# A change to a kernel

A Trainium2 kernel in raw Bass. Each change is traced through the code before it is run; then its result is given, and at the end why.

## The inputs

From the reference program:

~~~python
kernel_name = 'mk_vit_tower_cls_d1_tok_img1024_r4_1208ae'
~~~

The reference program's inputs, by name, type and shape:

~~~text
x: float32 [8, 64, 256, 4]
cls_tok: float32 [1, 1, 256]
L0_tok_Wq_w: float32 [64, 64]
L0_tok_Wq_b: float32 [64]
L0_tok_Wk_w: float32 [64, 64]
L0_tok_Wk_b: float32 [64]
L0_tok_Wv_w: float32 [64, 64]
L0_tok_Wv_b: float32 [64]
L0_tok_w_bias: float32 [256, 256]
L0_tok_out_w: float32 [256, 256]
L0_tok_out_b: float32 [256]
L0_tok_ln_g: float32 [256]
L0_tok_ln_b: float32 [256]
L0_tok_local_mask: bool [256, 256]
L0_attn_w_qkv: float32 [256, 3072]
L0_attn_reattn_w: float32 [16, 16]
L0_attn_ln_gamma: float32 [16]
L0_attn_ln_beta: float32 [16]
L0_attn_w_out: float32 [1024, 256]
L0_attn_b_out: float32 [256]
L0_ffn_w_gate: float32 [1024, 256]
L0_ffn_w_up: float32 [1024, 256]
L0_ffn_w_down: float32 [256, 1024]
~~~

## The kernel

This version passes the check below. Parts that the changes do not touch are left out, as marked.

~~~python
from contextlib import ExitStack
import concourse.bass as bass
from concourse import mybir
F32 = mybir.dt.float32
BF16 = mybir.dt.bfloat16
U8 = mybir.dt.uint8
U32 = mybir.dt.uint32
ALU = mybir.AluOpType
ACT = mybir.ActivationFunctionType
AX = mybir.AxisListType.X
P = 128
B = 8
T = 256
TT = T // P
M = 256
MC = M // P
# ... lines 17 to 19 left out
HP = H // 2
# ... lines 21 to 28 left out
NO = HP // 2
FI = 1024
# ... lines 31 to 35 left out
QMAX = 127.0
QEPS = 1e-5
# ... lines 38 to 53 left out
        self.sem, self.n = sem, len(steps)
        self.order = {s: i + 1 for i, s in enumerate(steps)}
        assert len(self.order) == self.n
    def at(self, b, step):
        return b * self.n + self.order[step]
    def before(self, b, step):
        return b * self.n + self.order[step] - 1
def is_(b, n):
    return isinstance(b, int) and b == n
def build(nc, t):
    with ExitStack() as ctx:
        def sb(name, shape, dt=F32):
            return ctx.enter_context(nc.sbuf_tensor(name, shape, dt))
        def sem(name):
            return ctx.enter_context(nc.semaphore(name))
        def stage(name, steps):
            return Stage(sem(name), steps)
# ... lines 71 to 91 left out
        w_gate = sb("w_gate", [P, MC, FI], BF16)
        w_up = sb("w_up", [P, MC, FI], BF16)
# ... lines 94 to 99 left out
        xt = sb("xt", [P, MC, T])
        xr = sb("xr", [P, TT, M])
        kv = sb("kv", [P, TT, MC, 2, P])
        th = sb("th", [P, MC, T])
# ... lines 104 to 132 left out
        sqb = sb("sqb", [P, 2, 1024])
# ... lines 134 to 138 left out
        an = sb("an", [P, TT, HP, AW, 2])
# ... lines 140 to 151 left out
        obias = sb("obias", [P, HP])
        ot = sb("ot", [P, HP, T + 1])
        otc = sb("otc", [P, HP, B])
# ... lines 155 to 159 left out
        rs_f = sb("rs_f", [P, TT])
        xf = xn
# ... lines 162 to 169 stand in the diff
        s2 = sb("s2", [P, TT])
        s2u = sb("s2u", [P, TT])
        cd = sb("cd", [P, TT])
# ... lines 173 to 176 left out
        big = [ctx.enter_context(nc.psum_tensor(f"big{i}", [P, 1024], F32)) for i in range(3)]
        small = ctx.enter_context(nc.psum_tensor("small", [P, 1024], F32))
        bank = [big[2][:, 0:512], big[2][:, 512:1024], small[:, 0:512], small[:, 512:1024]]
        projected = [big[2], small]
        def mix_place(n):
            return big[(n + 2) % 3]
# ... lines 183 to 189 stand in the diff
        s_w3 = sem("s_w3")
        s_xt = sem("s_xt")
        s_xr = sem("s_xr")
        s_sh = [[sem(f"s_sh{slot}{part}") for part in range(2)] for slot in range(2)]
# ... lines 194 to 204 stand in the diff
        setup_dve = stage("setup_dve", [
            "ones", "nh", "er", "ack", "hbq", "cst", "cag", "cve", "wb", "cn", "ct",
# ... lines 207 to 209 left out
        setup_act = stage("setup_act", ["ew", "qc"])
        setup_pe = stage("setup_pe", ["ct", "q", "k", "v", "z", "tot"])
        setup_pool = stage("setup_pool", ["crs"] + [(x, i) for i in range(3) for x in ("r", "w", "c")])
        pairs, grps, mixes = range(HP), range(NGRP), range(NMIX)
        pe_a = stage("pe_a", [("kv", 0), ("kv", 1), "q", "den", "num", "h", "xt"])
        act_a = stage("act_a", [("ek", 0), ("ek", 1), "tanh", "xt"])
        dve_a = stage("dve_a", [("kv", 0), ("kv", 1), "rd", "t", "y", "h1", ("st", 0), ("st", 1), ("ag", 0),
                                ("ag", 1), "ve", ("n", 0), ("n", 1), ("st2", 0), ("st2", 1), ("ag2", 0),
                                ("ag2", 1), "ve2", ("n2", 0), ("n2", 1)])
        pool_a = stage("pool_a", ["res", ("ekv", 0), ("ekv", 1), "rs", "g", "b", "rs2"])
        pool_h = stage("pool_h", ["hold"])
        pool_x = stage("pool_x", ["xnv"])
        pool_r = stage("pool_r", [x for n in mixes for x in [(y, n) for y in ("x", "yy", "w")]
                                  + (["qx", "qyy", "qw", "cyy", "cw"] if n == 4 else [])])
        pe_s = stage("pe_s", [("qk", 0), "class", ("s", 0), ("qk", 1)]
                     + [x for p in pairs[1:] for x in ([("qk", p + 1)] if p < HP - 1 else []) + [("s", p)]] + ["pt"])
        act_s = stage("act_s", [("q", 0)] + [x for p in pairs for x in
                      ([("q", p + 1)] if p < HP - 1 else []) + [("e", p)] + ([("eck", p // 2)] if p % 2 else [])
                      ] + ["eq"])
        finish = ["tot", "r", "pck", ("p", 0)]
        dve_s = stage("dve_s", ["sck", "sq", "mq", "nq"]
# ... lines 231 to 254 left out
        ff = ffn_stages("f", TT)
        fc = ffn_stages("fc", 1)
# ... lines 257 to 289 left out
        def _(sp):
            def load(b):
# ... lines 292 to 295 left out
                if not is_(b, 0):
                    sp.dma_start(xt[:], t["x_t"][b]).then_inc(s_xt, 16)
# ... lines 298 to 310 left out
            def store(b):
                for tt in range(TT):
                    sp.wait_ge(ff["dve"].sem, ff["dve"].at(b, ("o", tt)))
                    sp.dma_start(out_d[b, 1 + tt * P:1 + (tt + 1) * P, :], h3[:, tt, :]).then_inc(s_out, 16)
            def iteration(b, do_scores, do_mixer):
# ... lines 316 to 318 left out
                if do_mixer:
# ... lines 320 to 322 left out
            sp.dma_start(xt[:], t["x_t"][0]).then_inc(s_xt, 16)
# ... lines 324 to 337 left out
            sp.wait_ge(fc["dve"].sem, fc["dve"].at(0, ("o", 0)))
            sp.dma_start(out_d[:, 0, :], h3[0:B, 0, :]).then_inc(s_out, 16)
            sp.wait_ge(s_out, 16 * (B * TT + 1))
# ... lines 341 to 349 stand in the diff
                    last.then_inc(pe_a.sem, 1)
            def mixer_q(b):
                if not is_(b, 0):
                    pe.wait_ge(dve_s.sem, dve_s.at(b - 1, "pckt"))
                for c in range(MC):
                    last = mm(bank[2][:, c * T:(c + 1) * T], w_q_tok[:], xt[:, c, :], start=True, stop=True)
                last.then_inc(pe_a.sem, 1)
            def mixer_sums(b):
                pe.wait_ge(act_a.sem, act_a.at(b, ("ek", 1)))
                pe.wait_ge(dve_a.sem, dve_a.at(b, ("kv", 1)))
                if not is_(b, 0) and not is_(b, 1):
                    pe.wait_ge(act_o.sem, act_o.at(b - 2, ("o", 1, NO - 1)))
# ... lines 362 to 369 left out
            def mixer_out(b):
                pe.wait_ge(dve_a.sem, dve_a.at(b, "y"))
                pe.wait_ge(act_a.sem, act_a.at(b, "tanh"))
# ... lines 373 to 379 left out
            def mixer_turn(b):
                for tt in range(TT):
                    pe.wait_ge(dve_a.sem, dve_a.at(b, ("n2", tt)))
                    if tt == 0 and not is_(b, 0):
                        pe.wait_ge(dve_r.sem, dve_r.at(b - 1, "ca"))
                    for c in range(MC):
# ... lines 386 to 392 stand in the diff
                    pe.wait_ge(setup_dve.sem, setup_dve.at(0, "mean"))
                def class_scores():
                    if not is_(b, 0):
                        pe.wait_ge(dve_r.sem, dve_r.at(b - 1, ("a", NMIX - 3)))
                    for it in range(TT):
                        for c in range(MC):
                            mm(big[1][:, it * H:(it + 1) * H], xnt[:, c, it * P:(it + 1) * P],
                               u_q[:, c, :], start=(c == 0), stop=(c == MC - 1))
                    for c in range(MC):
                        last = mm(big[1][0:H, 64:64 + T], u_k[:, c, :], xnt[:, c, :],
                                  start=(c == 0), stop=(c == MC - 1))
                    last.then_inc(pe_s.sem, 1)
                def qk(p):
                    if p >= 2:
                        pe.wait_ge(act_s.sem, act_s.at(b, ("q", p - 2)))
                    elif p == 1:
                        if not is_(b, 0):
                            pe.wait_ge(dve_o.sem, dve_o.at(b - 1, ("h3", 0)))
                    elif not is_(b, 0):
# ... lines 412 to 418 left out
                def dots(p):
                    pe.wait_ge(act_s.sem, act_s.at(b, ("q", p)))
                    if p >= 2:
                        pe.wait_ge(act_s.sem, act_s.at(b, ("e", p - 2)))
                    elif p == 1:
                        pe.wait_ge(dve_s.sem, dve_s.at(b, "sq"))
                    elif not is_(b, 0):
                        pe.wait_ge(dve_r.sem, dve_r.at(b - 1, ("a", NMIX - 1)))
                    for it in range(TT):
                        for j in range(2):
                            last = mm(big[p % 2][:, (j * TT + it) * T:(j * TT + it + 1) * T],
# ... lines 430 to 435 left out
                if first_project:
                    first_project()
                dots(0)
                qk(1)
# ... lines 440 to 445 stand in the diff
                pe.wait_ge(dve_s.sem, dve_s.at(b, "sq"))
                for it in range(TT):
# ... lines 448 to 464 left out
            def mix_heads(b, n):
                it, jt, hf = group(n)
# ... lines 467 to 473 stand in the diff
                    pe.wait_ge(act_s.sem, act_s.at(b, ("e", HP - 1)))
                    if not is_(b, B - 1):
                        pe.wait_ge(dve_a.sem, dve_a.at(b + 1, "y"))
                    else:
                        pe.wait_ge(act_o.sem, act_o.at(b - 1, ("o", 1, NO - 1)))
# ... lines 479 to 483 left out
            def values(b, tt, hf):
                if (tt, hf) == (0, 0):
                    pe.wait_ge(pool_x.sem, pool_x.at(b, "xnv"))
                    if not is_(b, 0):
                        pe.wait_ge(ff["dve"].sem, ff["dve"].at(b - 1, ("o", 0)))
                elif (tt, hf) == (0, 1):
                    if not is_(b, 0):
                        pe.wait_ge(ff["dve"].sem, ff["dve"].at(b - 1, ("o", 1)))
                    else:
                        pe.wait_ge(act_v.sem, act_v.at(b, (0, 0)))
                elif (tt, hf) == (1, 0):
# ... lines 495 to 502 left out
            def attend(b, it, g):
                cols = slice(0, P + 2) if it == 0 else mixed(it)
                n = cols.stop - cols.start
                if g == 0:
                    pe.wait_ge(dve_r.sem, dve_r.at(b, "ca" if it == 0 else ("a", NMIX - 1)))
                    if it == 0:
                        if is_(b, 0):
                            pe.wait_ge(setup_dve.sem, setup_dve.at(0, "one_col"))
                        pe.wait_ge(act_v.sem, act_v.at(b, (1, 1)))
                if it == 1 and g == 1 and not is_(b, B - 1) and not is_(b, B - 2):
                    pe.wait_ge(dve_a.sem, dve_a.at(b + 2, ("kv", 0)))
                if it == 0 and g == 1 and not is_(b, B - 1):
                    pe.wait_ge(act_a.sem, act_a.at(b + 1, "xt"))
                if g >= 2:
                    pe.wait_ge(act_o.sem, act_o.at(b, ("o", it, g - 2)))
                for q in range(2):
                    for j in range(2):
                        h = 4 * g + 2 * q + j
                        for jt in range(TT):
                            last = mm(o_bank(it, g)[j * DH:(j + 1) * DH, q * T:q * T + n],
                                      v[:, jt, h * DH:(h + 1) * DH], an[:, jt, h // 2, cols, h % 2],
                                      start=(jt == 0), stop=(jt == TT - 1))
                last.then_inc(pe_o.sem, 1)
            def project(b, it):
                pe.wait_ge(act_o.sem, act_o.at(b, ("o", it, NO - 1)))
                if it == 1 and not is_(b, B - 1):
                    pe.wait_ge(dve_s.sem, dve_s.at(b + 1, "pckt"))
                    if not is_(b, B - 2):
                        pe.wait_ge(act_a.sem, act_a.at(b + 2, "tanh"))
                dst = bank[2][:, it * M:(it + 1) * M]
                for p in range(HP):
                    mm(dst, ot[:, p, in_ot(it)], w_out[:, p, :], start=(p == 0), stop=False)
# ... lines 535 to 558 stand in the diff
                                          w[:, c, hf * 512:(hf + 1) * 512], start=(c == 0), stop=(c == MC - 1))
                        last.then_inc(st["pe"].sem, 1)
                def turn_h(tt):
                    pe.wait_ge(st["dve"].sem, st["dve"].at(b, ("r2", tt)))
                    if tt and not is_(b, B - 1):
                        pe.wait_ge(act_v.sem, act_v.at(b + 1, (0, 0)))
                    elif tt:
                        pe.wait_ge(st["dve"].sem, st["dve"].at(b, ("o", tt - 1)))
                    elif st is fc:
                        pe.wait_ge(ff["dve"].sem, ff["dve"].at(B - 1, ("o", 1)))
                    for k in range(FK):
                        last = nc.tensor.transpose(bank3_bf[:, k * P:k * P + rows], hq[0:rows, k * P:(k + 1) * P],
                                                   ident_bf[0:rows, 0:rows])
                    last.then_inc(st["pe"].sem, 1)
                def down(tt):
                    pe.wait_ge(st["act"].sem, st["act"].at(b, ("ht", tt)))
                    for k in range(FK):
                        last = mm(bank[3][0:rows, 0:M], hqt[:, k, 0:rows], w_down[:, k, :],
                                  start=(k == 0), stop=(k == FK - 1))
                    last.then_inc(st["pe"].sem, 1)
                return turn_x, gate_up, turn_h, down
# ... lines 580 to 613 left out
            def iteration(b, do_scores, do_mixer):
                mix_heads(b, 3)
                if not is_(b, 0):
                    ffn(b - 1, ff, P, TT)[-1](1)
# ... lines 618 to 625 left out
                if do_scores:
                    mixer_turn(b + 1)
                attend(b, 0, 0)
# ... lines 629 to 647 stand in the diff
                project(b, 1)
                turn_h(0)
                if do_mixer:
                    mixer_out(b + 2)
                down(0)
                turn_x(1)
                gate_up(1)
                if do_scores:
                    begin_mixing(b + 1)
                turn_h(1)
                if not do_scores:
                    down(1)
            pe.wait_ge(s_w1, 16 * len(SETUP_MIXER))
            mixer_kv(0)
            mixer_q(0)
            setup_turn_class()
            mixer_sums(0)
            mixer_out(0)
            setup_class_qk()
# ... lines 667 to 675 stand in the diff
            begin_mixing(0)
            iteration(0, True, True)
# ... lines 678 to 685 left out
            turn_x, gate_up, turn_h, down = ffn(0, fc, B, 1)
            turn_x(0)
            gate_up(0)
            turn_h(0)
            down(0)
        @block.scalar
        def _(act):
            A = nc.scalar.activation
            def mixer_tanh(b):
# ... lines 695 to 699 left out
                A(th[:], bank[2][:, :].rearrange("p (c l) -> p c l", c=MC), ACT.Tanh, bias=half_bq[:, 0:1],
                  scale=0.5).then_inc(act_a.sem, 1)
            def mixer_exp(b):
                for st in range(TT):
                    act.wait_ge(dve_a.sem, dve_a.at(b, ("kv", st)))
                    A(kv[:, st, :, 0, :], kv[:, st, :, 0, :], ACT.Exp).then_inc(act_a.sem, 1)
            def mixer_turned(b):
                act.wait_ge(pe_a.sem, pe_a.at(b, "xt"))
                if not is_(b, 0):
                    act.wait_ge(pe_s.sem, pe_s.at(b - 1, ("s", HP - 1)))
# ... lines 710 to 712 left out
            def scores(b, before_last=None):
                def q(p):
                    act.wait_ge(pe_s.sem, pe_s.at(b, ("qk", p)))
                    A(qk_t[:, p % 2, :, :], projected[p % 2][:, :].rearrange("p (w l) -> p w l", w=2)[:, :, 0:T],
                      ACT.Copy).then_inc(act_s.sem, 1)
                q(0)
                for p in pairs:
                    g = p // 2
                    if p < HP - 1:
                        q(p + 1)
                    elif before_last:
                        before_last()
                    act.wait_ge(dve_s.sem, dve_s.at(b, ("nb", p)))
                    if not (is_(b, 0) and g < 2):
                        act.wait_ge(s_sh[g % 2][p % 2], 16 * 2 * (b * 2 + g // 2))
                    for j in range(2):
                        for it in range(TT):
                            h = 2 * p + j
                            last = A(pst[:, g % 2, h % GH, it, :],
                                     big[p % 2][:, (j * TT + it) * T:(j * TT + it + 1) * T], ACT.Exp,
                                     bias=nb[:, h, it:it + 1], scale=SCALE, accum_out=sums[:, h, it:it + 1])
                    last.then_inc(act_s.sem, 1)
                    if p % 2:
                        act.wait_ge(dve_s.sem, dve_s.at(b, ("d", g)))
                        hs = slice(g * GH, (g + 1) * GH)
                        A(eck[:, hs, :], dck[:, hs, :], ACT.Exp).then_inc(act_s.sem, 1)
                act.wait_ge(dve_s.sem, dve_s.at(b, "nq"))
                if not is_(b, 0):
                    act.wait_ge(pe_r.sem, pe_r.at(b - 1, "ca"))
                A(pq[:], sqc[:], ACT.Exp, bias=nq[:, 0:1], scale=SCALE, accum_out=sumq[:, 0:1]).then_inc(act_s.sem, 1)
            def square(b, n):
# ... lines 744 to 746 left out
                if n < 2 and not is_(b, 0):
                    act.wait_ge(ff["dve"].sem, ff["dve"].at(b - 1, ("r2", n)))
                A(sqb[:, n % 2, :], mix_place(n)[:, :], ACT.Square, scale=0.5).then_inc(act_r.sem, 1)
            def root(b, n):
# ... lines 751 to 753 left out
                A(y0[:, n % 2, :], var[:, n % 2, :], ACT.Ln, bias=eps_re[:, 0:1]).then_inc(act_r.sem, 1)
                act.wait_ge(act_r.sem, act_r.at(b, ("ln", n)))
                A(y0[:, n % 2, :], y0[:, n % 2, :], ACT.Exp, scale=-0.5).then_inc(act_r.sem, 1)
            def begin_mixing(b):
# ... lines 758 to 763 left out
                A(s257, bank[2][0:H, 64:64 + T + 1], ACT.Square, scale=0.5).then_inc(act_r.sem, 1)
                square(b, 1)
            def mix(b, do_scores):
                for n in mixes[1:]:
# ... lines 768 to 774 left out
                    elif n == 3:
                        act.wait_ge(pe_r.sem, pe_r.at(b, "cv"))
                        A(cvar, bank[3][0:H, 0:T + 1], ACT.Identity, bias=eps_re[0:H, 0:1]).then_inc(act_r.sem, 1)
                        A(cln, bank[3][0:H, 0:T + 1], ACT.Ln, bias=eps_re[0:H, 0:1]).then_inc(act_r.sem, 1)
                        act.wait_ge(act_r.sem, act_r.at(b, "cln"))
                        A(cln, cln, ACT.Exp, scale=-0.5).then_inc(act_r.sem, 1)
                        act.wait_ge(dve_r.sem, dve_r.at(b, "qv"))
                        A(qln[:], qvar[:], ACT.Ln, bias=eps_re[:, 0:1]).then_inc(act_r.sem, 1)
                        act.wait_ge(act_r.sem, act_r.at(b, "qln"))
                        A(qy0[:], qln[:], ACT.Exp, scale=-0.5).then_inc(act_r.sem, 1)
# ... lines 785 to 788 left out
                    elif n == 6:
                        attend(b, 0, 0)
                for g in range(1, NO):
                    attend(b, 0, g)
            def attend(b, it, g):
                act.wait_ge(pe_o.sem, pe_o.at(b, ("o", it, g)))
                if g == 0 and not is_(b, 0):
                    act.wait_ge(pool_o.sem, pool_o.at(b - 1, "oc"))
                    act.wait_ge(pe_o.sem, pe_o.at(b - 1, ("out", it)))
                if it == 0:
                    for q in range(2):
                        p = 2 * g + q
                        last = A(obias[:, p:p + 1], o_bank(it, g)[:, q * T + ONE:q * T + ONE + 1], ACT.Copy,
                                 scale=beta[:, p:p + 1])
                    last.then_inc(act_o.sem, 1)
                    act.wait_ge(act_o.sem, act_o.at(b, ("ob", g)))
                dst = slice(0, P + 1) if it == 0 else in_ot(it)
                n = dst.stop - dst.start
                for q in range(2):
                    p = 2 * g + q
                    last = A(ot[:, p, dst], o_bank(it, g)[:, q * T:q * T + n], ACT.Identity, bias=obias[:, p:p + 1],
                             scale=gamma[:, p:p + 1])
                last.then_inc(act_o.sem, 1)
            def values(b, tt, hf):
                if (tt, hf) == (0, 0) and not is_(b, 0):
                    act.wait_ge(pe_o.sem, pe_o.at(b - 1, ("o", 1, NO - 1)))
                act.wait_ge(pe_v.sem, pe_v.at(b, (tt, hf)))
# ... lines 816 to 828 stand in the diff
                if tt:
                    act.wait_ge(st["pe"].sem, st["pe"].at(b, ("dn", tt - 1)))
                A(hqt[:, :, 0:rows], bank3_bf[:, 0:FK * P].rearrange("p (k l) -> p k l", k=FK)[:, :, 0:rows],
                  ACT.Copy).then_inc(st["act"].sem, 1)
            def iteration(b, do_scores, do_mixer):
                mix(b, do_scores)
                if do_scores:
# ... lines 836 to 852 stand in the diff
            for dst, src in SETUP_ACT:
                act.dma_start(dst, src).then_inc(s_w2, 16)
# ... lines 855 to 857 left out
            A(ew_t[:], ew_t[:], ACT.Exp).then_inc(setup_act.sem, 1)
# ... lines 859 to 861 left out
            A(v[:, 0, :], big[0][:, :], ACT.Copy).then_inc(setup_act.sem, 1)
            mixer_turned(0)
            scores(0)
# ... lines 865 to 868 left out
            for b in range(1, B - 2):
                iteration(b, True, True)
# ... lines 871 to 877 stand in the diff
            V = nc.vector
            def norm_stats(b, st, src, rows, tiles, stats, mv, ve, names):
                s, a, e = names
                c, r = slice(tiles[0], tiles[-1] + 1), slice(0, rows)
                for tt in tiles:
                    V.bn_stats(stats[r, tt, :], src[r, tt, :]).then_inc(st.sem, 1)
                dve.wait_ge(st.sem, st.at(b, (s, tiles[-1])))
                V.memset(ve[r, c], 0.0)
                for tt in tiles:
                    V.bn_aggr(mv[r, tt, :], stats[r, tt, :]).then_inc(st.sem, 1)
                dve.wait_ge(st.sem, st.at(b, (a, tiles[-1])))
                V.tensor_scalar(ve[r, c], mv[r, c, 1], EPS_LN, None, ALU.add).then_inc(st.sem, 1)
            def norm_apply(b, st, src, dst, rows, tiles, mv, rs, pool_st, pool_step):
                dve.wait_ge(pool_st.sem, pool_st.at(b, pool_step))
                r = slice(0, rows)
                for tt in tiles:
                    V.tensor_scalar(dst[r, tt, :], src[r, tt, :], mv[r, tt, 0:1], rs[r, tt:tt + 1],
                                    ALU.subtract, ALU.mult).then_inc(st.sem, 1)
            def mixer_in(b):
                if not is_(b, 0):
                    dve.wait_ge(pe_a.sem, pe_a.at(b - 1, "num"))
                for st in range(TT):
                    dve.wait_ge(pe_a.sem, pe_a.at(b, ("kv", st)))
                    V.tensor_tensor(kv[:, st, :, :, :].rearrange("p c a d -> p c (a d)"),
                                    bank[st][:, :].rearrange("p (c x) -> p c x", c=MC),
                                    b_kv[:, :].unsqueeze(1).to_broadcast([P, MC, 2 * P]), ALU.add)\
                        .then_inc(dve_a.sem, 1)
            def mixer_y(b):
                th_f, yt_f = th[:].rearrange("p c l -> p (c l)"), yt[:].rearrange("p c l -> p (c l)")
# ... lines 907 to 911 left out
                dve.wait_ge(act_a.sem, act_a.at(b, "tanh"))
                V.scalar_tensor_tensor(out=th_f, in0=th_f, scalar=1.0, in1=yt_f, op0=ALU.add, op1=ALU.mult)\
# ... lines 914 to 918 left out
            def mixer_out(b):
# ... lines 920 to 923 left out
                V.tensor_tensor(h2[:].rearrange("p t m -> p (t m)"), bank[2][:, :],
                                xr[:].rearrange("p t m -> p (t m)"), ALU.add).then_inc(dve_a.sem, 1)
                dve.wait_ge(dve_a.sem, dve_a.at(b, "h1"))
                norm_stats(b, dve_a, h2, P, range(TT), st_a, mv_a, ve_a, ("st", "ag", "ve"))
            def mixer_first_norm(b):
                norm_apply(b, dve_a, h2, h2, P, range(TT), mv_a, rs_a, pool_a, "rs")
            def mixer_stats(b):
                dve.wait_ge(pool_a.sem, pool_a.at(b, "b"))
# ... lines 932 to 938 stand in the diff
                    .then_inc(dve_s.sem, 1)
                V.tensor_copy(sqc[:, 0:T], big[1][0:H, 64:64 + T]).then_inc(dve_s.sem, 1)
# ... lines 941 to 944 left out
                if first:
                    first()
                def finish_group(g):
                    hs = slice(g * GH, (g + 1) * GH)
                    dve.wait_ge(act_s.sem, act_s.at(b, ("eck", g)))
                    V.tensor_tensor(tot[:, hs, :], sums[:, hs, :], eck[:, hs, :], ALU.add).then_inc(dve_s.sem, 1)
# ... lines 951 to 965 left out
                for p in pairs:
                    hs = slice(2 * p, 2 * p + 2)
                    dve.wait_ge(pe_s.sem, pe_s.at(b, ("s", p)))
                    V.reduce_max(mx[:, hs, :], big[p % 2][:, :].rearrange("p (h t l) -> p h t l", h=2, t=TT), AX)\
# ... lines 970 to 973 left out
                    if p % 2:
                        g = slice(p // 2 * GH, (p // 2 + 1) * GH)
# ... lines 976 to 981 stand in the diff
                        finish_group(p // 2 - 1)
                    if p in between:
                        between[p]()
                finish_group(NGRP - 1)
                normalise(NGRP - 1, 1)
                dve.wait_ge(act_s.sem, act_s.at(b, "eq"))
# ... lines 988 to 993 left out
            def variance(b, n):
                dve.wait_ge(act_r.sem, act_r.at(b, ("sq", n)))
                V.reduce_sum(var[:, n % 2, :], sqb[:, n % 2, :].rearrange("p (c g) -> p c g", g=H), AX)\
                    .then_inc(dve_r.sem, 1)
            def mix(b, do_scores):
                def class_parts():
                    dve.wait_ge(pool_r.sem, pool_r.at(b, "cw"))
                    V.scalar_tensor_tensor(out=qrs[:], in0=qw[:], scalar=-3.0, in1=qy0[:], op0=ALU.add, op1=ALU.mult)\
                        .then_inc(dve_r.sem, 1)
                    V.scalar_tensor_tensor(out=cw, in0=cw, scalar=-3.0, in1=cln, op0=ALU.add, op1=ALU.mult)\
# ... lines 1004 to 1007 left out
                    V.tensor_tensor(an[:, :, :, CQ, :], bank[2][:, 0:TT * H].rearrange("p (t a b) -> p t a b", t=TT, b=2),
                                    qrs[:].unsqueeze(2).unsqueeze(3).to_broadcast([P, TT, HP, 2]), ALU.mult)\
                        .then_inc(dve_r.sem, 1)
                    V.tensor_tensor(ack[0:H, :], bank[2][0:H, 64:64 + T + 1], cw, ALU.mult).then_inc(dve_r.sem, 1)
                for n in mixes:
# ... lines 1013 to 1021 left out
                    V.scalar_tensor_tensor(out=rstd[:, n % 2, :], in0=nww[:, n % 2, :], scalar=-3.0, in1=y0[:, n % 2, :],
                                           op0=ALU.add, op1=ALU.mult).then_inc(dve_r.sem, 1)
# ... lines 1024 to 1044 left out
            def project(b, it):
                dve.wait_ge(pe_o.sem, pe_o.at(b, ("out", it)))
                if it == 0:
                    dve.wait_ge(pool_h.sem, pool_h.at(b, "hold"))
                    if not is_(b, 0):
                        dve.wait_ge(s_out, 16 * TT * b)
                V.tensor_tensor(h3[:, it, :], bank[2][:, it * M:(it + 1) * M], hold[:, it, :], ALU.add)\
                    .then_inc(dve_o.sem, 1)
            def ffn_stats(b, st, rows, tt, before):
                dve.wait_ge(*before)
                norm_stats(b, st["dve"], h3, rows, [tt], st_f, mv_f, ve_f, ("st", "ag", "ve"))
            def ffn_norm(b, st, rows, tt):
                s, r, c = st["dve"], slice(0, rows), slice(tt, tt + 1)
                if st is ff and tt == 0 and not is_(b, B - 1):
                    dve.wait_ge(pe_a.sem, pe_a.at(b + 1, "xt"))
                norm_apply(b, s, h3, xf, rows, [tt], mv_f, rs_f, st["pool"], ("rs", tt))
                dve.wait_ge(s.sem, s.at(b, ("n", tt)))
                V.tensor_reduce(am[r, c], xf[r, tt, :], AX, ALU.max, apply_absolute_value=True).then_inc(s.sem, 1)
                dve.wait_ge(s.sem, s.at(b, ("am", tt)))
                V.tensor_scalar(am[r, c], am[r, c], QEPS, 1.0 / QMAX, ALU.max, ALU.mult).then_inc(s.sem, 1)
                dve.wait_ge(s.sem, s.at(b, ("amc", tt)))
                V.reciprocal(sx[r, c], am[r, c]).then_inc(s.sem, 1)
            def ffn_quant(b, st, rows, tt):
                s, r, c = st["dve"], slice(0, rows), slice(tt, tt + 1)
                dve.wait_ge(s.sem, s.at(b, ("sx", tt)))
                if not is_(b, 0):
                    dve.wait_ge(st["pe"].sem, st["pe"].at(b - 1, ("xt", tt)))
                V.tensor_scalar(xf[r, tt, :], xf[r, tt, :], sx[r, c], ROUND, ALU.mult, ALU.add)\
                    .then_inc(s.sem, 1)
# ... lines 1074 to 1084 stand in the diff
                ffn_quant(b, st, rows, tt)
                if after:
                    after()
            def ffn_h(b, st, rows, tt, between=None, after_hh=None, after_ah=None):
                s, r, c = st["dve"], slice(0, rows), slice(tt, tt + 1)
# ... lines 1090 to 1099 stand in the diff
                    after_hh()
                dve.wait_ge(s.sem, s.at(b, ("hh", tt)))
                V.tensor_reduce(ah[r, c], w, AX, ALU.max, apply_absolute_value=True).then_inc(s.sem, 1)
# ... lines 1103 to 1113 stand in the diff
                V.tensor_scalar(w, w, s2u[r, c], ROUND, ALU.mult, ALU.add).then_inc(s.sem, 1)
                dve.wait_ge(s.sem, s.at(b, ("r1", tt)))
                if tt:
                    dve.wait_ge(st["pe"].sem, st["pe"].at(b, ("ht", tt - 1)))
                V.tensor_scalar(hq[r, :], w, ROUND, None, ALU.subtract).then_inc(s.sem, 1)
            def ffn_out(b, st, rows, tt):
                s, r = st["dve"], slice(0, rows)
                dve.wait_ge(st["pe"].sem, st["pe"].at(b, ("dn", tt)))
                V.scalar_tensor_tensor(out=h3[r, tt, :], in0=bank[3][r, 0:M], scalar=cd[r, tt:tt + 1],
                                       in1=h3[r, tt, :], op0=ALU.mult, op1=ALU.add).then_inc(s.sem, 1)
            def iteration(b, do_scores, do_mixer):
                mix(b, do_scores)
                h3_0 = dve_o.sem, dve_o.at(b, ("h3", 0))
                if do_scores:
# ... lines 1128 to 1141 stand in the diff
                ffn_x(b, ff, P, 1, (dve_o.sem, dve_o.at(b, ("h3", 1))), lambda: ffn_out(b, ff, P, 0))
                if do_mixer:
                    mixer_out(b + 2)
                ffn_h(b, ff, P, 1, None, (lambda: mixer_first_norm(b + 2)) if do_mixer else None,
                      (lambda: variance(b + 1, 0)) if do_scores else None)
                if not do_scores:
                    ffn_out(b, ff, P, 1)
# ... lines 1149 to 1163 left out
            then(V.tensor_scalar(ve_f[:, 0:1], mv_f[:, 0, 1:2], EPS_LN, None, ALU.add))
# ... lines 1165 to 1168 left out
            mixer_in(0)
# ... lines 1170 to 1206 left out
            then(V.tensor_tensor(prod, v[:, 0, :], big[1][:, :], ALU.mult))
# ... lines 1208 to 1215 left out
            then(V.tensor_tensor(v_gamma, bank[3][:, 0:HP], gamma[:], ALU.mult))
            then(V.tensor_tensor(vbt[:, :, H], bank[3][:, 0:HP], beta[:], ALU.mult))
            done("vg")
            then(V.tensor_tensor(vbt[:, :, 0:H], sel, v_gamma.unsqueeze(2).to_broadcast([P, HP, H]), ALU.mult))
            dve.wait_ge(s_w3, 16 * len(SETUP_FFN))
            for i in range(3):
                then(V.tensor_reduce(w_mean[:, i:i + 1], raw[i], mybir.AxisListType.XY, ALU.add,
# ... lines 1223 to 1225 left out
            then(V.tensor_scalar(w_mean[:], bank[3][:, M:M + 3], 1.0 / (FI * M), None, ALU.mult))
            done("mean")
# ... lines 1228 to 1235 stand in the diff
            variance(0, 0)
            iteration(0, True, True)
# ... lines 1238 to 1243 left out
            V.tensor_tensor(h3[0:B, 0, :], bank[2][0:B, 0:M], cls_row[0:B, :], ALU.add).then_inc(dve_c.sem, 1)
            ffn_x(0, fc, B, 0, (dve_c.sem, dve_c.at(0, "h3")))
            ffn_h(0, fc, B, 0)
            ffn_out(0, fc, B, 0)
        @block.gpsimd
        def _(pool):
# ... lines 1250 to 1255 left out
            def power(b, st, src, ve, rs, rows, c, step):
                pool.wait_ge(src.sem, src.at(b, step))
                G.tensor_tensor(rs[0:rows, c], ve[0:rows, c], neg_half[0:rows, c], ALU.pow).then_inc(st.sem, 1)
            def residual(b):
# ... lines 1260 to 1262 left out
                G.tensor_tensor(xr[:], xr[:], tok_out_b[:].unsqueeze(1).to_broadcast([P, TT, M]), ALU.add)\
# ... lines 1264 to 1279 left out
            def copy_xn(b):
                pool.wait_ge(act_a.sem, act_a.at(b, "xt"))
# ... lines 1282 to 1295 left out
            def newton_class(b):
                pool.wait_ge(dve_r.sem, dve_r.at(b, "qv"))
                G.tensor_tensor(qx[:], qvar[:], eps_re[:, 0:1].to_broadcast([P, TT]), ALU.add).then_inc(pool_r.sem, 1)
# ... lines 1299 to 1317 left out
            def class_columns(b):
                pool.wait_ge(act_o.sem, act_o.at(b, ("o", 0, NO - 1)))
# ... lines 1320 to 1352 left out
            for i, w in enumerate((w_gate, w_up, w_down)):
# ... lines 1354 to 1356 left out
                G.tensor_scalar(raw[i], raw[i], -ROUND, 1.0, ALU.add, ALU.mult).then_inc(setup_pool.sem, 1)
# ... lines 1358 to 1420 left out
~~~

## The check

Each version is built for the chip and then run in the instruction-level simulator with its race detector on. The run must end, and the outputs must be finite and agree with the reference within bounds. A version can fail by a data race, a semaphore race, a deadlock, NaN or inf, wrong values, a read of memory that it has not written, or a refusal by the build. The simulator fills memory that was never written with NaN and refuses most reads of bytes that still belong to an earlier tile. The race detector takes semaphore waits and drains, with what follows from them, as order. Queue order serves between TensorE's matmuls and transposes, except in the row-tile case below; on another engine it does not order a compute instruction's write after an earlier compute instruction's read, whatever the distance. It also counts as data races, when nothing orders them, two engines on one PSUM bank and 32-partition quadrant, reads included; two matmuls from different row tiles of one tiling mode into one bank and quadrant; and two Pool instructions in which different Q7 cores both read or both write the same 16 partitions, the cores being counted from each operand's start partition. A wait on an engine's compute instruction covers its earlier compute instructions. Most reads of SBUF or PSUM bytes last written under another tensor's name are refused, padding included.

## Change 1, to the kernel above

~~~diff
--- before.py
+++ after.py
@@ -162,8 +162,6 @@
         am = sb("am", [P, TT])
         sx = sb("sx", [P, TT])
         cg = sb("cg", [P, TT])
-        cg_half = sb("cg_half", [P, TT])
-        cgu = sb("cgu", [P, TT])
         ah = sb("ah", [P, TT])
         hm = sb("hm", [P, TT])
         cu = sb("cu", [P, TT])
@@ -183,7 +181,10 @@
         def o_bank(it, g):
             return bank[(3, 2)[g % 2] if it == 0 else (3, 0)[g % 2]]
         bank3_bf = bank[3].bitcast(BF16)
+        bank2_bf = bank[2].bitcast(BF16)
         big0_bf = big[0][:, :].bitcast(BF16)
+        def turned_x(ahead):
+            return bank2_bf[:, T * 2:T * 2 + MC * P] if ahead else big0_bf[:, 0:MC * P]
         s_w1 = sem("s_w1")
         s_w = sem("s_w")
         s_w2 = sem("s_w2")
@@ -194,11 +195,11 @@
         s_out = sem("s_out")
         def ffn_stages(tag, tiles):
             each = range(tiles)
-            x_part = ["st", "ag", "ve", "n", "am", "amc", "sx", "q1", "q2", "cg", "cgh", "cu", "cgu"]
-            h_part = ["t", "hh", "ah", "th", "s2", "s2u", "cd", "r1", "r2"]
+            x_part = ["st", "ag", "ve", "n", "am", "amc", "sx", "q1", "q2", "cg", "cu"]
+            h_part = ["hh", "ah", "th", "s2", "s2u", "cd", "r1", "r2"]
             return dict(
                 pe=stage(f"pe_{tag}", [(x, tt) for tt in each for x in ("xt", "g", "gu", "ht", "dn")]),
-                act=stage(f"act_{tag}", [(x, tt) for tt in each for x in ("xt", "tanh", "ht")]),
+                act=stage(f"act_{tag}", [(x, tt) for tt in each for x in ("xt", "silu", "ht")]),
                 dve=stage(f"dve_{tag}", [(x, 0) for x in x_part + h_part] + [(x, tt) for tt in each[1:] for x in x_part]
                           + [("o", 0)] + [(x, tt) for tt in each[1:] for x in h_part + ["o"]]),
                 pool=stage(f"pool_{tag}", [("rs", tt) for tt in each]))
@@ -341,9 +342,9 @@
         @block.tensor
         def _(pe):
             mm = nc.tensor.matmul
-            def mixer_kv(b):
+            def mixer_kv(b, tiles=range(TT)):
                 pe.wait_ge(s_xt, 16 * (b + 1))
-                for st in range(TT):
+                for st in tiles:
                     for c in range(MC):
                         last = mm(bank[st][:, c * T:(c + 1) * T], xt[:, c, st * P:(st + 1) * P], w_kv_tok[:],
                                   start=True, stop=True)
@@ -386,7 +387,7 @@
                         last = nc.tensor.transpose(bank[2][:, c * T + tt * P:c * T + (tt + 1) * P],
                                                    xn[:, tt, c * P:(c + 1) * P], ident[:])
                 last.then_inc(pe_a.sem, 1)
-            def scores(b, first_project=None):
+            def scores(b, first_project=None, before_last=None):
                 pe.wait_ge(act_a.sem, act_a.at(b, "xt"))
                 if is_(b, 0):
                     pe.wait_ge(dve_a.sem, dve_a.at(b, "h1"))
@@ -440,6 +441,8 @@
                 for p in pairs[1:]:
                     if p < HP - 1:
                         qk(p + 1)
+                    elif before_last:
+                        before_last()
                     dots(p)
             def turn_class(b):
                 pe.wait_ge(dve_s.sem, dve_s.at(b, ("pck", NGRP - 1)))
@@ -467,7 +470,10 @@
                 if n >= 3:
                     pe.wait_ge(dve_r.sem, dve_r.at(b, ("a", n - 3)))
                 elif n and not is_(b, 0):
-                    pe.wait_ge(ff["dve"].sem, ff["dve"].at(b - 1, (("t", "hh")[n - 1], 1)))
+                    if n == 1:
+                        pe.wait_ge(ff["act"].sem, ff["act"].at(b - 1, ("silu", 1)))
+                    else:
+                        pe.wait_ge(ff["dve"].sem, ff["dve"].at(b - 1, ("hh", 1)))
                 elif n == 0:
                     for s in s_sh[0] + s_sh[1]:
                         pe.wait_ge(s, 16 * 2 * (NGRP // 2) * (b + 1))
@@ -535,24 +541,24 @@
                 mm(dst, ack[:, it * P:(it + 1) * P], z_cls[:], start=False, stop=True).then_inc(pe_o.sem, 1)
             def ffn(b, st, rows, tiles):
                 def turn_x(tt):
+                    ahead = st is ff and tt == 0 and not is_(b, B - 1)
                     if tt:
                         pe.wait_ge(st["dve"].sem, st["dve"].at(b, ("hh", tt - 1)))
                     elif st is fc:
                         pe.wait_ge(ff["dve"].sem, ff["dve"].at(B - 1, ("hh", 1)))
-                    elif not is_(b, B - 1):
-                        pe.wait_ge(act_s.sem, act_s.at(b + 1, ("e", HP - 2)))
                     pe.wait_ge(st["dve"].sem, st["dve"].at(b, ("q2", tt)))
                     for c in range(MC):
-                        last = nc.tensor.transpose(big0_bf[:, c * P:c * P + rows],
+                        last = nc.tensor.transpose(turned_x(ahead)[:, c * P:c * P + rows],
                                                    xq[0:rows, tt, c * P:(c + 1) * P], ident_bf[0:rows, 0:rows])
                     last.then_inc(st["pe"].sem, 1)
-                def gate_up(tt):
+                def gate_up(tt, parts=(0, 1)):
                     pe.wait_ge(st["act"].sem, st["act"].at(b, ("xt", tt)))
                     if st is ff and tt == 0 and is_(b, 0):
                         pe.wait_ge(setup_pool.sem, setup_pool.at(0, ("c", 2)))
-                    for k, w in enumerate((w_gate, w_up)):
-                        if k and st is ff and tt == 0 and not is_(b, B - 1):
-                            pe.wait_ge(act_s.sem, act_s.at(b + 1, ("e", HP - 1)))
+                    for k in parts:
+                        w = (w_gate, w_up)[k]
+                        if st is ff and tt == 0 and not is_(b, B - 1):
+                            pe.wait_ge(act_s.sem, act_s.at(b + 1, ("e", HP - 2 + k)))
                         for hf in range(2):
                             for c in range(MC):
                                 last = mm(big[k][0:rows, hf * 512:(hf + 1) * 512], xqt[:, c, tt * P:tt * P + rows],
@@ -629,19 +635,26 @@
                 attend(b, 0, 1)
                 attend(b, 0, 2)
                 attend(b, 0, 3)
+                turn_x, gate_up, turn_h, down = ffn(b, ff, P, TT)
+                def before_last():
+                    turn_x(0)
+                    if do_mixer:
+                        mixer_kv(b + 2, [0])
                 if do_scores:
-                    scores(b + 1, lambda: project(b, 0))
+                    scores(b + 1, lambda: project(b, 0), before_last)
+                    if do_mixer:
+                        mixer_kv(b + 2, [1])
                 else:
                     project(b, 0)
-                turn_x, gate_up, turn_h, down = ffn(b, ff, P, TT)
-                turn_x(0)
-                gate_up(0)
+                    turn_x(0)
+                attend(b, 1, 0)
+                gate_up(0, [0])
+                attend(b, 1, 1)
+                gate_up(0, [1])
                 if do_scores:
                     turn_class(b + 1)
-                if do_mixer:
-                    mixer_kv(b + 2)
-                for g in range(NO):
-                    attend(b, 1, g)
+                attend(b, 1, 2)
+                attend(b, 1, 3)
                 if do_mixer:
                     mixer_q(b + 2)
                     mixer_sums(b + 2)
@@ -667,9 +680,9 @@
             mixer_turn(0)
             setup_class_value()
             setup_totals()
-            scores(0)
+            scores(0, None, lambda: mixer_kv(1, [0]))
+            mixer_kv(1, [1])
             turn_class(0)
-            mixer_kv(1)
             mixer_q(1)
             mixer_sums(1)
             mixer_out(1)
@@ -816,13 +829,16 @@
                 A(v[:, tt, hf * 512:(hf + 1) * 512], bank[3][:, :], ACT.Copy).then_inc(act_v.sem, 1)
             def ffn_x(b, st, rows, tt):
                 act.wait_ge(st["pe"].sem, st["pe"].at(b, ("xt", tt)))
+                ahead = st is ff and tt == 0 and not is_(b, B - 1)
                 A(xqt[:, :, tt * P:tt * P + rows],
-                  big0_bf[:, 0:MC * P].rearrange("p (c l) -> p c l", c=MC)[:, :, 0:rows],
+                  turned_x(ahead).rearrange("p (c l) -> p c l", c=MC)[:, :, 0:rows],
                   ACT.Copy).then_inc(st["act"].sem, 1)
-            def ffn_tanh(b, st, rows, tt):
+            def ffn_silu(b, st, rows, tt):
+                if tt == 0:
+                    nc.scalar.preload_act_table_set("silu_and_others")
                 act.wait_ge(st["pe"].sem, st["pe"].at(b, ("g", tt)))
-                act.wait_ge(st["dve"].sem, st["dve"].at(b, ("cgh", tt)))
-                A(sqb[0:rows, tt, :], big[0][0:rows, :], ACT.Tanh, scale=cg_half[0:rows, tt:tt + 1])\
+                act.wait_ge(st["dve"].sem, st["dve"].at(b, ("cg", tt)))
+                A(sqb[0:rows, tt, :], big[0][0:rows, :], ACT.Silu, scale=cg[0:rows, tt:tt + 1])\
                     .then_inc(st["act"].sem, 1)
             def ffn_h(b, st, rows, tt):
                 act.wait_ge(st["pe"].sem, st["pe"].at(b, ("ht", tt)))
@@ -836,17 +852,16 @@
                     scores(b + 1, lambda: ffn_x(b, ff, P, 0))
                 else:
                     ffn_x(b, ff, P, 0)
-                ffn_tanh(b, ff, P, 0)
-                attend(b, 1, 0)
                 if do_mixer:
                     mixer_exp(b + 2)
-                for g in range(1, NO):
+                ffn_silu(b, ff, P, 0)
+                for g in range(NO):
                     attend(b, 1, g)
                 if do_mixer:
                     mixer_tanh(b + 2)
                 ffn_h(b, ff, P, 0)
                 ffn_x(b, ff, P, 1)
-                ffn_tanh(b, ff, P, 1)
+                ffn_silu(b, ff, P, 1)
                 if do_scores:
                     begin_mixing(b + 1)
                 ffn_h(b, ff, P, 1)
@@ -871,7 +886,7 @@
             iteration(B - 2, True, False)
             iteration(B - 1, False, False)
             ffn_x(0, fc, B, 0)
-            ffn_tanh(0, fc, B, 0)
+            ffn_silu(0, fc, B, 0)
             ffn_h(0, fc, B, 0)
         @block.vector
         def _(dve):
@@ -932,7 +947,7 @@
                 norm_stats(b, dve_a, h2, P, range(TT), st_a, mv_a, ve_a, ("st2", "ag2", "ve2"))
             def mixer_norm(b):
                 norm_apply(b, dve_a, h2, xn, P, range(TT), mv_a, rs_a, pool_a, "rs2")
-            def scores(b, first=None, between={}):
+            def scores(b, first=None, between={}, after_last=None):
                 dve.wait_ge(pe_s.sem, pe_s.at(b, "class"))
                 V.tensor_scalar(nsck[:].rearrange("p h t -> p t h"),
                                 big[1][:, 0:TT * H].rearrange("p (t h) -> p t h", t=TT), -SCALE, None, ALU.mult)\
@@ -976,6 +991,8 @@
                         dve.wait_ge(dve_s.sem, dve_s.at(b, ("nb", p)))
                         V.tensor_tensor(dck[:, g, :], nb[:, g, :], nsck[:, g, :], ALU.subtract)\
                             .then_inc(dve_s.sem, 1)
+                        if p == HP - 1 and after_last:
+                            after_last()
                         if p > 2:
                             normalise(p // 2 - 1, 1)
                     elif p:
@@ -1074,11 +1091,7 @@
                 dve.wait_ge(s.sem, s.at(b, ("q1", tt)))
                 V.tensor_scalar(xq[r, tt, :], xf[r, tt, :], ROUND, None, ALU.subtract).then_inc(s.sem, 1)
                 V.tensor_tensor(cg[r, c], am[r, c], w_mean[r, 0:1], ALU.mult).then_inc(s.sem, 1)
-                dve.wait_ge(s.sem, s.at(b, ("cg", tt)))
-                V.tensor_scalar(cg_half[r, c], cg[r, c], 0.5, None, ALU.mult).then_inc(s.sem, 1)
                 V.tensor_tensor(cu[r, c], am[r, c], w_mean[r, 1:2], ALU.mult).then_inc(s.sem, 1)
-                dve.wait_ge(s.sem, s.at(b, ("cu", tt)))
-                V.tensor_tensor(cgu[r, c], cg_half[r, c], cu[r, c], ALU.mult).then_inc(s.sem, 1)
             def ffn_x(b, st, rows, tt, before, after=None):
                 ffn_stats(b, st, rows, tt, before)
                 ffn_norm(b, st, rows, tt)
@@ -1090,10 +1103,7 @@
                 w = sqb[r, tt, :]
                 if between:
                     between()
-                dve.wait_ge(st["act"].sem, st["act"].at(b, ("tanh", tt)))
-                V.scalar_tensor_tensor(out=w, in0=w, scalar=1.0, in1=big[0][r, :], op0=ALU.add, op1=ALU.mult)\
-                    .then_inc(s.sem, 1)
-                dve.wait_ge(s.sem, s.at(b, ("t", tt)))
+                dve.wait_ge(st["act"].sem, st["act"].at(b, ("silu", tt)))
                 dve.wait_ge(st["pe"].sem, st["pe"].at(b, ("gu", tt)))
                 V.tensor_tensor(w, big[1][r, :], w, ALU.mult).then_inc(s.sem, 1)
                 if after_hh:
@@ -1103,11 +1113,11 @@
                 if after_ah:
                     after_ah()
                 dve.wait_ge(s.sem, s.at(b, ("ah", tt)))
-                V.tensor_scalar(hm[r, c], ah[r, c], cgu[r, c], QEPS, ALU.mult, ALU.max).then_inc(s.sem, 1)
+                V.tensor_scalar(hm[r, c], ah[r, c], cu[r, c], QEPS, ALU.mult, ALU.max).then_inc(s.sem, 1)
                 dve.wait_ge(s.sem, s.at(b, ("th", tt)))
                 V.reciprocal(s2[r, c], hm[r, c]).then_inc(s.sem, 1)
                 dve.wait_ge(s.sem, s.at(b, ("s2", tt)))
-                V.tensor_scalar(s2u[r, c], s2[r, c], QMAX, cgu[r, c], ALU.mult, ALU.mult).then_inc(s.sem, 1)
+                V.tensor_scalar(s2u[r, c], s2[r, c], QMAX, cu[r, c], ALU.mult, ALU.mult).then_inc(s.sem, 1)
                 V.tensor_scalar(cd[r, c], hm[r, c], 1.0 / QMAX, w_mean[r, 2:3], ALU.mult, ALU.mult)\
                     .then_inc(s.sem, 1)
                 dve.wait_ge(s.sem, s.at(b, ("s2u", tt)))
@@ -1128,14 +1138,12 @@
                     def first():
                         project(b, 0)
                         ffn_stats(b, ff, P, 0, h3_0)
-                    scores(b + 1, first, {0: lambda: ffn_norm(b, ff, P, 0), 1: lambda: ffn_quant(b, ff, P, 0)})
+                    scores(b + 1, first, {0: lambda: ffn_norm(b, ff, P, 0), 1: lambda: ffn_quant(b, ff, P, 0)},
+                           (lambda: mixer_in(b + 2)) if do_mixer else None)
                 else:
                     project(b, 0)
                     ffn_x(b, ff, P, 0, h3_0)
-                if do_mixer:
-                    ffn_h(b, ff, P, 0, lambda: mixer_in(b + 2))
-                else:
-                    ffn_h(b, ff, P, 0)
+                ffn_h(b, ff, P, 0)
                 if do_mixer:
                     mixer_y(b + 2)
                 project(b, 1)
@@ -1228,8 +1236,7 @@
             then(V.tensor_scalar(w_mean[:], w_mean[:], QEPS, None, ALU.max))
             done("meanc")
             then(V.reciprocal(w_scale, w_mean[:]))
-            scores(0)
-            mixer_in(1)
+            scores(0, None, {}, lambda: mixer_in(1))
             mixer_y(1)
             mixer_out(1)
             mixer_first_norm(1)
~~~

### Trace

1. The hunks, in diff order:
- `cg_half` and `cgu` are removed.
- `bank2_bf` and `turned_x(ahead)` are added. The ahead form is bf16 columns 512:768 of `bank[2]`; the other form is `big0_bf[:, 0:256]`.
- FFN stages: `cgh`, `cgu` and `t` are dropped, and `tanh` becomes `silu`.
- `mixer_kv` takes `tiles`; it writes `bank[0]`/`bank[1]`, the two halves of `big[2]`.
- PE `scores` gets `before_last`, called before `dots(HP-1)`.
- `mix_heads` n=1 now waits on ACT `silu`.
- `turn_x` loses its wait on `("e", HP - 2)` and may target `bank[2]`. `gate_up` is splittable and waits for `("e", HP-2+k)`.
- PE iteration: `turn_x(0)` and `mixer_kv(b+2,[0])` move ahead of the last dots. `attend(b,1,*)` interleaves with `gate_up`.
- Setup: `mixer_kv(1)` is split around the last dots.
- ACT: `ffn_x` reads `turned_x`, `ffn_silu` replaces tanh, and `mixer_exp` moves earlier.
- DVE: `after_last` runs `mixer_in(b+2)` inside scores. The half and product scalars go, and `ffn_h` uses `cu`.

2. Sizes. `o_bank` is attended for g=0..3 with `NO = HP // 2`, so HP=8 and H=16. `small` is [P,1024] fp32, two banks: `bank[2]` is columns 0:512, `bank[3]` is 512:1024. The ahead view, bf16 512:768, is fp32 columns 256:384 of `bank[2]`, in bounds.

3. Arithmetic. Before: (tanh(cg·g/2)+1)·g·u, scaled by cg·cu/2. Now: silu(cg·g)·u, scaled by `cu`. Since silu(x)=x(1+tanh(x/2))/2, the products agree. `hm`, `s2u` and `cd` follow consistently, `cd` being built from `hm`. The `cu` increment precedes everything in `ffn_h`, and the wait on `("ah", tt)` covers it. The values hold.

4. Stage counts. `x_part` now ends cg, cu, and `ffn_quant` issues q1, q2, cg, cu in that order. `h_part` starts at hh, where `ffn_h` now starts. ACT issues xt, silu, ht. The counts match.

5. Can `mix_heads(b, 1)` overwrite `big[0]` too soon? `mix_place(1)` is `big[0]`. The only late reader left is the Silu activation of tile 1, and `("silu", 1)` is waited for. `big[1]` is guarded by `("hh", 1)`. Closed.

6. The moved `mixer_kv(b+2, [0])` writes `big[2][:, 0:512]`. The last scores user of that bank is `qk(6)` (6%2=0), read by ACT `q(6)`. `dots(6)` on PE waits for `("q", 6)` just before, so the bank is free. `mixer_kv([1])` comes later still. The same argument covers `scores(0, None, lambda: mixer_kv(1, [0]))`. Closed.

7. The moved `turn_x(0)`. PE order in `scores(b+1)`: for p=6, `qk(7)` then `dots(6)`; for p=7, `before_last()` then `dots(7)`. `qk(7)` fills `projected[1]`, which is `small`. ACT copies it in `q(7)`: `projected[p % 2][:, :].rearrange("p (w l) -> p w l", w=2)[:, :, 0:T]`. With l=512 that reads `small` columns 0:256 and 512:768, so it reads `bank[2]` on all 128 partitions. `turn_x(0)` writes columns 256:384 of the same bank on all 128 partitions. The bytes are disjoint; the bank and quadrants are the same. Question: is `q(7)` finished before the transposes?

8. The act_s order is q0, q1, e0, q2, e1, eck0, ..., q6, e5, eck2, q7, e6, e7, eck3, eq. Waits PE has passed before `turn_x(0)`: `qk(7)` waits `("q", 5)`; `dots(6)` waits `("q", 6)` and `("e", 4)`. None reaches q7, which lies beyond e5 and eck2. `dots(7)` waits `("q", 7)`, but it is issued after `before_last()`. Inside `turn_x(0)` with ahead true, the only wait left is `pe.wait_ge(st["dve"].sem, st["dve"].at(b, ("q2", tt)))`. The old `("e", HP - 2)` wait, which implied q7, is deleted.

9. Could q2 imply q7 through DVE? q2 comes from `ffn_quant(b, ff, P, 0)`, keyed `1:` in `between`, so DVE issues it after handling pair 1. DVE then goes on to `("s", 2)`. Nothing there depends on `qk(7)`, let alone on ACT's copy of it. No path exists in the printed lines.

10. Reverse order: ACT `q(7)` waits only for `("qk", 7)`, issued before the transposes. The pair is therefore unordered both ways. In time too they come close: PE may finish `dots(6)` while ACT is in e5, and ACT's next steps are eck2 and then q7. The Trainium skill's PSUM page states that a TensorE write and a ScalarE read on one bank and quadrant collide even at disjoint columns. First trip: `iteration(0, True, True)` has b=0, so ahead is true. The same holds for each b up to B-2=6; at b=7 ahead is false and `big[0]` is used.

11. Other users of `bank[2]`. DVE `project(b, 0)` reads it, and precedes q2 on the path through h3 and the statistics, so it is ordered. The `ffn_x` read is followed by `project(b, 1)`, behind `gate_up(0)`, which waits `("xt", 0)`. Only q7 is open.

12. Deadlock? ACT between e6 and e7 waits for `turn_x(0)`, which PE issues before `dots(7)`. `attend(b,1,1)` waits `("kv", 0)` of b+2, which DVE reaches after `("s", 7)` and `nb`, both already enabled. `gate_up(0,[0])` waits xt and e6. `attend(b,1,2)` waits for ACT `attend(b,1,0)`, which follows `mixer_exp` (needs kv) and Silu (needs `("g",0)` and cg). No cycle shows. Whether the load of `xt` for b+2 can come early enough rests on lines left out.

13. Weighing. The arithmetic, counts and other banks hold. The fault is the pair of `turn_x(0)` transposes into `bank[2]` and ACT `q(7)` reading `bank[2]`, unordered from the first iteration on every schedule. The forecast is a reported PSUM bank conflict, a data race.

Verdict before the run: it fails with a data race (chance of passing: 6 in 100).

### Result

The version failed with a data race.

~~~text
PsumBankConflict: PSUM bank conflict (core 0): Activation READ(small) and the earlier PE WRITE(small) both use PSUM bank 6, partitions 0-31, and nothing orders them: the earlier instruction is PE instruction #337 and engine Activation is only synchronized with PE instructions through #331.
Prior Instruction I-776 :  PE Matmult out=[dt.bfloat16@small_set+640:[[2048, 128], [1, 128]]] in=[dt.bfloat16@ident_bf_set:[[128, 128], [1, 128]], dt.bfloat16@xq_set+128:[[512, 128], [1, 128]]] start_tensor_calc=True stop_tensor_calc=True is_transpose=True tile_size=(128, 128) tile_position=(0, 0)  update:S[pe_f]++1
Current Instruction I-3817 : ACT Activation wait:S[pe_s]>=33 out=[dt.float32@qk_t_set+512:[[1024, 128], [1, 512]]] in=[dt.float32@small_set:[[1024, 128], [512, 2], [1, 256]], 0, 1, 0] func=ActivationFunctionType.Copy  update:S[act_s]++1
~~~

## Trying a fix

Steps 7 to 10 found it. PE #337 is the second `turn_x(0)` transpose, `small` bf16 offset 640; the Activation waiting `S[pe_s]>=33` is `q(7)` of b=1 (18 + 15, `("qk", 7)`). PE must wait for that copy when `ahead` holds, as the deleted `("e", HP - 2)` wait ensured.

~~~diff
--- before.py
+++ after.py
@@ -547,4 +547,6 @@
                     elif st is fc:
                         pe.wait_ge(ff["dve"].sem, ff["dve"].at(B - 1, ("hh", 1)))
+                    if ahead:
+                        pe.wait_ge(act_s.sem, act_s.at(b + 1, ("q", HP - 1)))
                     pe.wait_ge(st["dve"].sem, st["dve"].at(b, ("q2", tt)))
                     for c in range(MC):
~~~

The transposes into `bank[2]` now follow ACT `q(7)`. No cycle arises there: `qk(7)` is issued before `before_last()`, and ACT runs `q(7)` before its own `before_last()`, which waits for the transposes. No stage count changes. The remaining risk is a second fault in the earlier `mixer_kv` and `mixer_in`, whose `xt` load depends on lines left out; that weighs less than the printed order, which closes. Chance of passing: 86 in 100.

The patched version passed the check.

The run confirms that the wait on `("q", HP - 1)` removes the conflict and that no second fault shows; nothing was run on a chip. It cures the fault. `turn_x(0)` stays before `dots(7)`, but it and the `mixer_kv(b + 2, [0])` behind it can no longer overlap `q(7)`, a wait that `dots(7)` has anyway. The same wait in `before_last()` ahead of `turn_x(0)` would also do.

## Why change 1 failed

The rule comes from the Trainium skill's PSUM page: two engines on one bank and 32-partition quadrant need an order, even for disjoint columns. Before the change the transposes went to `big[0]` and stood behind `("e", HP - 2)`, which ACT reaches only after `q(7)`.

The result on a chip can be wrong: the page reports `PSUM_COLLISION` and mostly wrong read data when such accesses overlap. Whether these two overlap in time there is not run.

The trace in hindsight. The forecast was right. Steps 7 to 10 decided it, and the message names the pair that they name.

The patched version keeps the Silu arithmetic, the stage counts, the early `turn_x(0)` and `mixer_kv(b + 2, [0])`, and `mixer_in(b + 2)` inside the scores, so its pass agrees with steps 3 to 6. Step 12 left open the load of `xt`, whose lines are left out; the pass shows no fault there in the simulator.

To carry over. When an access is moved to another PSUM bank or ahead of a wait, list every other engine's reads and writes of that bank in the same 32-partition quadrants, disjoint columns included, and find for each the wait that orders the two, in one direction or the other.
